# A change to a kernel

A Trainium2 kernel in raw Bass. Each change is traced through the code before it is run; then its result is given, and at the end why.

## The inputs

From the reference program:

~~~python
kernel_name = 'mk_seq_postln_d1_jaxref_r4_38a46f'
~~~

The reference program's inputs, by name, type and shape:

~~~text
L0_attn_hidden_states: float32 [2, 2048, 256]
L0_attn_Wq: float32 [256, 1024]
L0_attn_Wk: float32 [256, 128]
L0_attn_Wv: float32 [256, 128]
L0_attn_Wo: float32 [512, 256]
L0_ffn_fast_b: float32 [16, 16]
L0_ffn_w_fc: float32 [1024, 256]
L0_ffn_w_proj: float32 [256, 1024]
L0_ffn_u: float32 [1024, 16]
L0_ffn_v: float32 [16, 256]
L0_ffn_gate: float32 []
~~~

## The kernel

This version passes the check below. Parts that the changes do not touch are left out, as marked.

~~~python
from contextlib import ExitStack
import numpy as np
import concourse.bass as bass
from concourse import mybir
F32 = mybir.dt.float32
F32R = mybir.dt.float32r
ALU = mybir.AluOpType
ACT = mybir.ActivationFunctionType
AX_X = mybir.AxisListType.X
P = 128
BATCH, SEQ, HID = 2, 2048, 256
HEADS, KVH, D = 8, 2, 64
ROT = D // 4
FFN, RANK = 1024, 16
EPS = 1e-5
CHUNK = 512
NCH = SEQ // CHUNK
PAIRS = HEADS // 2
UNITS = NCH * PAIRS
STEPS = SEQ // P
HC = HID // P
KEYCH = SEQ // CHUNK
TILES = CHUNK // P
PASSES = TILES * KEYCH
JT = FFN // P
STAGES = NCH + UNITS
RING = 4
SLOTS = 4
LEAD = 4
CYCLES = STEPS // 2
HEAD = 7
RECIP_CYCLES = (1, 2, 3, 4)
PARTS = len(RECIP_CYCLES)
AHEAD = 3
PRIME = 4
def done(n):
    return n + PRIME
def attention_cycles(eng, emit):
    for i in range(HEAD):
        emit(0, i // CYCLES, i % CYCLES)
    with eng.Fori(0, NCH - 1) as c:
        for i in range(HEAD, HEAD + PAIRS * CYCLES):
            emit(c, i // CYCLES, i % CYCLES)
    for i in range(HEAD, PAIRS * CYCLES):
        emit(NCH - 1, i // CYCLES, i % CYCLES)
def first(c, p):
    return isinstance(c, int) and c == 0 and p == 0
def exists(c, p, ahead):
    return not (isinstance(c, int) and c == NCH - 1 and p + ahead >= PAIRS)
def layer_kernel(nc, x, xT, wq, wk, wv, wo, fast_bT, w_fc, w_proj, uT, v_lr, gate, tables, ident_in, out):
    ctx = ExitStack()
    with ctx:
        def sb(name, shape, dt=F32):
            return ctx.enter_context(nc.sbuf_tensor(name, shape, dt))
        def ps(name, shape):
            return ctx.enter_context(nc.psum_tensor(name, shape, F32))
        def sem(name):
            return ctx.enter_context(nc.semaphore(name))
# ... lines 59 to 61 left out
        wo_sb = sb("wo_sb", [P, PAIRS, HID])
# ... lines 63 to 65 left out
        ident = sb("ident", [P, P])
# ... lines 67 to 75 left out
        og = sb("og", [P, UNITS, CHUNK])
# ... lines 77 to 81 left out
        probs = sb("probs", [P, RING, 2 * CHUNK])
# ... lines 83 to 92 left out
        rstd = sb("rstd", [P, TILES])
        scales = sb("scales", [P, 3, JT + HC])
        probs_halves = probs[:, :, :].rearrange("p r (h n) -> p r h n", h=2)
        acc_halves = acc[:, :, :].rearrange("p r (h n) -> p r h n", h=2)
        table = [tables_sb[:, i, :, :] for i in range(2)] + [probs_halves[:, i, :, :] for i in range(2)]
        raw = [raw_sb[:, i, :] for i in range(2)] + [probs_halves[:, 2, i, :] for i in range(2)]
        rot = [rot_sb[:, i, :] for i in range(2)] + [probs_halves[:, 3, i, :] for i in range(2)]
        high = [high_sb[:, i, :] for i in range(2)] + [acc_halves[:, i, 0, :].bitcast(F32R) for i in range(2)]
        low = [low_sb[:, i, :] for i in range(2)] + [acc_halves[:, i, 1, :].bitcast(F32R) for i in range(2)]
        attnT = probs[:, 0, :].rearrange("p (h n) -> p h n", h=HC)
        y1 = probs[:, 1, :].rearrange("p (i c) -> p i c", c=HID)
        x1s = [probs[:, 2 + i, :].rearrange("p (i c) -> p i c", c=HID) for i in range(2)]
        x1_high = low_sb[:, :, :]
        x1_low = high_sb[:, :, :]
        w_high, w_low = [ka[:, i, :].rearrange("p (h n) -> p h n", h=HC) for i in range(2)]
        y2 = oge[:, 0:2, :].rearrange("p a (b c) -> p (a b) c", c=HID)
        xres = acc[:, 0, :].rearrange("p (i c) -> p i c", c=HID)
        yout = acc[:, 1, :].rearrange("p (i c) -> p i c", c=HID)
        relu_ring = [raw[0], raw[1]] + [v_sb[:, i * TILES:(i + 1) * TILES, :].rearrange("p i n -> p (i n)")
# ... lines 112 to 123 left out
        sc = ps("sc", [P, 4, CHUNK])
# ... lines 125 to 145 left out
        q_ready = sem("q_ready")
        v_ready = sem("v_ready")
        max_ready = sem("max_ready")
        mt_ready = sem("mt_ready")
        scores_ready = sem("scores_ready")
        pv_done = sem("pv_done")
        den_ready = sem("den_ready")
        gate_ready = sem("gate_ready")
        attn_ready = sem("attn_ready")
        tr_ready = sem("tr_ready")
        x1t_ready = sem("x1t_ready")
        ffn1_ready = sem("ffn1_ready")
        ffn2_ready = sem("ffn2_ready")
        w_rounded = sem("w_rounded")
        w_split = sem("w_split")
        x1t_split = sem("x1t_split")
        PE_SEMS = [q_ready, v_ready, max_ready, mt_ready, scores_ready, pv_done, den_ready, gate_ready,
                   attn_ready, tr_ready, x1t_ready, ffn1_ready, ffn2_ready]
        q_copied = sem("q_copied")
        v_copied = sem("v_copied")
        rounded = [sem(f"rounded{i}") for i in range(SLOTS)]
        probs_ready = sem("probs_ready")
        gate_copied = sem("gate_copied")
        o_copied = sem("o_copied")
        attn_copied = sem("attn_copied")
        x1t_copied = sem("x1t_copied")
        relu_done = sem("relu_done")
        std_done = sem("std_done")
        sq_rounded = sem("sq_rounded")
        ACT_SEMS = [q_copied, v_copied, *rounded, probs_ready, gate_copied, o_copied, attn_copied,
                    x1t_copied, relu_done, sq_rounded, std_done, w_rounded]
        maxed = sem("maxed")
        max8_done = sem("max8_done")
        m_copied = sem("m_copied")
        sum_b = sem("sum_b")
        den_used = sem("den_used")
        recip_done = sem("recip_done")
        ln_chain = sem("ln_chain")
        res_done = sem("res_done")
# ... lines 185 to 190 left out
        DVE_SEMS = [maxed, max8_done, m_copied, sum_b, den_used, recip_done, ln_chain, res_done, sq_split, y2_summed,
# ... lines 192 to 197 left out
        POOL_SEMS = [w_split, sum_a, og_step, squared, *rope_step, *low_done]
# ... lines 199 to 201 left out
        FRONT = [("q", 0, 0, "dve"), ("k", 0, 1, "dve"), ("k", 1, 2, "pool"), ("k", 2, 3, "pool"),
                 ("k", 3, 0, "pool"), ("q", 1, 1, "pool"), ("q", 2, 0, "pool")]
        PRO = len(FRONT)
        per_batch = [sum(f[2] == slot for f in FRONT) + (UNITS - AHEAD + slot) // 2 * (slot < 2) for slot in range(SLOTS)]
        def front(s):
            return FRONT[s][2], sum(f[2] == FRONT[s][2] for f in FRONT[:s])
        def behind(p, c):
            slot = (p + 1) % 2
            return slot, sum(f[2] == slot for f in FRONT) + c * (PAIRS // 2) + p // 2
        def uses(stage, b):
            return b * per_batch[stage[0]] + stage[1]
        def placed_before(stage, b, more=0):
            slot, local = stage
            local = local + more
            return 96 * (1 + local + b * per_batch[slot])
        def rope_cos(eng, stage, b):
            slot, i = stage[0], uses(stage, b)
            eng.wait_ge(rot_placed[slot], 32 * (i + 1))
            eng.wait_ge(tables_loaded[slot], 16 * (i + 1))
            eng.tensor_tensor(raw[slot], raw[slot], table[slot][:, 0, :], ALU.mult).then_inc(rope_step[slot], 1)
        def rope_sin(eng, stage, b):
            slot = stage[0]
            eng.tensor_tensor(rot[slot], rot[slot], table[slot][:, 1, :], ALU.mult).then_inc(rope_step[slot], 1)
        def rope_add(eng, stage, b):
            slot, i = stage[0], uses(stage, b)
            eng.wait_ge(rope_step[slot], done(3 * i + 2))
            eng.tensor_tensor(raw[slot], raw[slot], rot[slot], ALU.add).then_inc(rope_step[slot], 1)
        def rope_low(eng, stage, b):
            slot, i = stage[0], uses(stage, b)
            eng.wait_ge(rounded[slot], done(i + 1))
            eng.wait_ge(placed[slot], placed_before(stage, b))
            eng.tensor_tensor(low[slot], raw[slot], high[slot].bitcast(F32), ALU.subtract).then_inc(low_done[slot], 1)
        def add_exponentials(eng, ops, b, c, p, t, hd, summed, after=None):
# ... lines 235 to 247 left out
        FRONT_BANKS = [misc, ob[:, :]]
        MAX_PAIRS = [sc[:, 0:2, :], sc[:, 2:4, :]]
        def score_bank(k, hd):
            return trio[:, (2 * (k % 2) + hd) % 3, :]
        ROTARY_ROWS = slice(0, P, 4)
        block = ctx.enter_context(nc.Block())
        @block.sync
        def _(sp):
# ... lines 256 to 271 left out
            def load_tables(stage, b, chunk, rows=slice(None)):
                slot = stage[0]
                sp.wait_ge(low_done[slot], done(uses(stage, b)))
                sp.dma_start(table[slot][rows], tables[rows, bass.ds(chunk, 1), :, :].rearrange("p a b n -> p (a b) n"))\
                  .then_inc(tables_loaded[slot], 16)
            def swap_rows(stage, number, b):
                slot = stage[0]
                sp.wait_ge(q_copied, done(b * STAGES + number + 1))
                for to, frm in ((0, 4), (4, 0)):
                    sp.dma_start(rot[slot][to::8], raw[slot][frm::8]).then_inc(rot_placed[slot], 16)
            def place(stage, b, targets):
                slot = stage[0]
                sp.wait_ge(low_done[slot], done(uses(stage, b) + 1))
                for part, hd, dst in targets:
                    src = raw_words(part[slot][hd * D:(hd + 1) * D])
                    sp.dma_start(raw_words(dst), src).then_inc(placed[slot], 16)
            def k_targets(n):
                keys = slice(n * CHUNK, (n + 1) * CHUNK)
                return [t for g in range(KVH) for t in (
                    (high, g, ka[0:D, g, keys]), (low, g, ka[D:P, g, keys]), (high, g, kb[D:P, g, keys]))]
            def q_targets(slot):
                return [t for hd in range(2) for t in (
                    (high, hd, qa[0:D, slot, hd, :]), (high, hd, qa[D:P, slot, hd, :]), (low, hd, qb[D:P, slot, hd, :]))]
            def place_max(b, c, p):
                sp.wait_ge(m_copied, done(b * UNITS + c * PAIRS + p + 1))
                sp.dma_start(raw_words(qb[0:1, p % PAIRS, :, :]), raw_words(mrow[:, :])).then_inc(m_placed, 16)
            def step(b):
                def emit(c, p, y):
                    if y == 1 and has_q(c, p):
                        load_tables(behind(p, c), b, c + (p + AHEAD) // PAIRS, ROTARY_ROWS)
                    if y == 2 and behind_exists(c, p):
                        place(behind(p - 1, c), b, q_targets((p - 1 + AHEAD) % PAIRS))
                    if y == 2 and has_q(c, p):
                        swap_rows(behind(p, c), PRO + c * PAIRS + p, b)
                    if y == 6 and exists(c, p, 1):
                        place_max(b, c, p + 1)
                return emit
            for slot in range(2):
                load_tables((slot, 0), 0, 0)
            with sp.Fori(0, BATCH) as b:
                sp.wait_ge(ones_set, 4)
                sp.wait_ge(y2_summed, done(b * NCH))
                def front_tables(s):
                    load_tables(front(s), b, FRONT[s][1] if FRONT[s][0] == "k" else 0,
                                ROTARY_ROWS if FRONT[s][2] < 2 else slice(None))
                def front_swap(s):
                    swap_rows(front(s), s, b)
                def front_place(s):
                    what, n = FRONT[s][0:2]
                    place(front(s), b, k_targets(n) if what == "k" else q_targets(n))
# ... lines 322 to 341 left out
                attention_cycles(sp, step(b))
                def load_residual(c):
                    n = b * NCH + c
                    if c == 0:
                        sp.wait_ge(og_step, done(2 * UNITS * (b + 1)))
                    sp.wait_ge(res_done, done(n * TILES))
                    sp.dma_start(xres, x_tiles[:, n, :, :]).then_inc(xres_loaded, 16)
                load_residual(0)
                with sp.If(b < BATCH - 1):
                    sp.wait_ge(gate_ready, done((b + 1) * UNITS))
                    sp.dma_start(xT_sb[:, :, :], xT_v[:, :, SEQ:2 * SEQ]).then_inc(xT_loaded, 16)
                    for slot in range(2):
                        sp.dma_start(table[slot][ROTARY_ROWS], tables[ROTARY_ROWS, 0, :, :])\
                          .then_inc(tables_loaded[slot], 16)
                load_residual(1)
                for c in range(NCH):
                    n = b * NCH + c
                    sp.wait_ge(post_done, done(n + 1))
                    sp.dma_start(out_tiles[:, n, :, :], yout).then_inc(y_stored, 16)
                    if c + 2 < NCH:
                        load_residual(c + 2)
            sp.wait_ge(y_stored, 16 * (BATCH * NCH + 1))
        @block.tensor
        def _(pe):
            for s in PE_SEMS:
                pe.sem_inc(s, PRIME)
            pe.wait_ge(ffn_loaded, 16 * 6)
            nc.tensor.matmul(misc[0:RANK, 0:HID], fbT_sb, v_lr_sb, start=True, stop=True).then_inc(setup_pe, 1)
            pe.wait_ge(setup_act, 1)
            for j in range(JT):
                mm = nc.tensor.matmul(sc[:, j // 2, (j % 2) * HID:(j % 2 + 1) * HID],
                                      uT_sb[:, j * P:(j + 1) * P], bv_sb, start=True, stop=True)
            mm.then_inc(setup_pe, 1)
            pe.wait_ge(setup_dve, 1)
            banks = [mx[:, 0, :], mx[:, 1, :], ob[:, :], misc]
            for h in range(HC):
                for j in range(JT):
                    tr = nc.tensor.transpose(banks[2 * h + j // 4][:, (j % 4) * P:(j % 4 + 1) * P],
                                             wfc_w[:, j, h * P:(h + 1) * P], ident[:, :])
            tr.then_inc(setup_pe, 1)
            pe.wait_ge(setup_dve, 2)
            for j in range(JT):
# ... lines 384 to 388 left out
            for i in range(2):
                mm = nc.tensor.matmul(misc[i * D:(i + 1) * D, 0:HID], ones[:, :], wp_scale[:, :],
                                      start=True, stop=True)
            mm.then_inc(setup_pe, 1)
            pe.wait_ge(setup_act, 3)
            def project(w, col, chunk, semaphore, bank):
                for h in range(HC):
                    mm = nc.tensor.matmul(bank, w[:, h, col:col + P],
                                          xT_sb[:, h, bass.ds(chunk * CHUNK, CHUNK)],
                                          start=(h == 0), stop=(h == HC - 1))
                mm.then_inc(semaphore, 1)
            def v_group(g, b):
                if g >= 2:
                    pe.wait_ge(v_copied, done(b * TILES + g - 1))
                for i in range(TILES):
                    tile = g * TILES + i
                    for h in range(HC):
                        mm = nc.tensor.matmul(mx[:, g % 2, i * P:(i + 1) * P], xT_sb[:, h, tile * P:(tile + 1) * P],
                                              wv_sb[:, h, :], start=(h == 0), stop=(h == HC - 1))
                mm.then_inc(v_ready, 1)
            def pass_of_two_heads(banks, pair, j):
                queries = slice(j % TILES * P, (j % TILES + 1) * P)
                keys = slice(j // TILES * CHUNK, (j // TILES + 1) * CHUNK)
                nc.tensor.matmul(banks[:, 0, :], qa[0:D, pair, 0, queries], ka[0:D, pair // 2, keys],
                                 start=True, stop=True)
                return nc.tensor.matmul(banks[:, 1, :], qa[D:P, pair, 1, queries], kb[D:P, pair // 2, keys],
                                        start=True, stop=True)
            def row_max(b, c, p, j):
                unit = b * UNITS + c * PAIRS + p
                if j == 0 and not first(c, p):
                    stage = behind(p - AHEAD, c)
                    pe.wait_ge(placed[stage[0]], placed_before(stage, b, 1))
                pe.wait_ge(maxed, done(unit * PASSES + j - 1))
                pass_of_two_heads(MAX_PAIRS[j % 2], p % PAIRS, j).then_inc(max_ready, 1)
            def max_transpose(b, c, p, bank):
                pe.wait_ge(max8_done, done(b * UNITS + c * PAIRS + p + 1))
                nc.tensor.transpose(bank[0:2 * TILES, 0:P], max8[:, :], ident[:, :]).then_inc(mt_ready, 1)
# ... lines 426 to 441 left out
            def weighted_v(b, c, p, t):
                n = (b * UNITS + c * PAIRS + p) * STEPS + t
                kv = p % PAIRS // 2
                pe.wait_ge(probs_ready, done(2 * (n + 1)))
                if t == 0:
                    pe.wait_ge(o_copied, done(b * UNITS + c * PAIRS + p))
                for hd in range(2):
                    mm = nc.tensor.matmul(ob[hd * D:(hd + 1) * D, :], v_sb[:, t, kv * D:(kv + 1) * D],
                                          probs[:, t % RING, hd * CHUNK:(hd + 1) * CHUNK],
                                          start=(t == 0), stop=(t == STEPS - 1))
                mm.then_inc(pv_done, 1)
            def denominators(b, c, p, bank):
                unit = b * UNITS + c * PAIRS + p
                pe.wait_ge(sum_a, done((unit + 1) * STEPS))
                pe.wait_ge(sum_b, done((unit + 1) * STEPS))
                for hd in range(2):
                    mm = nc.tensor.matmul(bank[hd * D:(hd + 1) * D, :], ones[:, :],
                                          acc[:, p % 2, hd * CHUNK:(hd + 1) * CHUNK], start=True, stop=True)
                mm.then_inc(den_ready, 1)
            def step(b):
                def emit(c, p, y):
                    unit = b * UNITS + c * PAIRS + p
                    def look_ahead(j):
                        ahead = 1 + j // PASSES
                        if exists(c, p, ahead):
                            row_max(b, c, p + ahead, j % PASSES)
# ... lines 468 to 478 left out
                    if (y == 1 and not first(c, p)) or (y == 2 and has_q(c, p)) or (y == 6 and exists(c, p, 1)) or y == 7:
                        pe.wait_ge(probs_ready, done(2 * (unit * STEPS + 2 * y + 1)))
                    if y == 1 and not first(c, p):
                        denominators(b, c, p - 1, side)
# ... lines 483 to 485 left out
                        max_transpose(b, c, p + 1, side)
                    if y == 7:
                        project(wqg_sb, HEADS * D + p % PAIRS * P, c, gate_ready, side)
                    look_ahead(LEAD + 2 * y)
                    look_ahead(LEAD + 2 * y + 1)
                    weighted_v(b, c, p, 2 * y)
                    weighted_v(b, c, p, 2 * y + 1)
                return emit
            def output_projection(n, c):
                pe.wait_ge(attn_copied, done(n * HC))
                if c >= 2:
                    pe.wait_ge(x1t_split, done((n - 1) * HC))
                for h in range(HC):
                    for p in range(PAIRS):
                        mm = nc.tensor.matmul(sc[:, h, :], wo_sb[:, p, h * P:(h + 1) * P],
                                              og[:, c * PAIRS + p, :], start=(p == 0), stop=(p == PAIRS - 1))
                    mm.then_inc(attn_ready, 1)
            def output_transposes(n):
                pe.wait_ge(attn_copied, done((n + 1) * HC))
                pe.wait_ge(res_done, done(n * TILES))
                for i in range(TILES):
                    for h in range(HC):
                        tr = nc.tensor.transpose(sc[:, 2 + i // 2, (i % 2) * HID + h * P:(i % 2) * HID + (h + 1) * P],
                                                 attnT[:, h, i * P:(i + 1) * P], ident[:, :])
                    if i % 2:
                        tr.then_inc(tr_ready, 1)
            def x1_transposes(n, x1, attention_copies):
                pe.wait_ge(x1_done, done((n + 1) * TILES))
                pe.wait_ge(attn_copied, done(attention_copies))
                for h in range(HC):
                    for i in range(TILES):
                        tr = nc.tensor.transpose(sc[:, h, i * P:(i + 1) * P], x1[:, i, h * P:(h + 1) * P], ident[:, :])
                    tr.then_inc(x1t_ready, 1)
            def ffn_up(n):
                for j in range(JT):
                    if j >= 2:
                        pe.wait_ge(relu_done, done(n * JT + j - 1))
                    else:
                        pe.wait_ge(relu_done, done(n * JT))
                    for w, x1t in ((w_high, x1_high), (w_low, x1_high), (w_high, x1_low)):
                        for h in range(HC):
                            if j == 0 and w is w_high:
                                pe.wait_ge(x1t_copied if x1t is x1_high else x1t_split, done(n * HC + h + 1))
                            mm = nc.tensor.matmul(mx[:, j % 2, :], w[:, h, j * P:(j + 1) * P], x1t[:, h, :],
                                                  start=(w is w_high and x1t is x1_high and h == 0),
                                                  stop=(x1t is x1_low and h == HC - 1))
                    mm.then_inc(ffn1_ready, 1)
            def ffn_down(n, hidden_tiles):
                for j in hidden_tiles:
                    if j == 0:
                        pe.wait_ge(y2_done, done(n * TILES))
                    pe.wait_ge(sq_split, done(n * JT + j + 1))
                    for i in range(TILES):
                        bank = (ob if i < 2 else misc)[:, (i % 2) * HID:(i % 2 + 1) * HID]
                        for part in (sq_high, sq_low):
                            mm = nc.tensor.matmul(bank, part[:, j, i * P:(i + 1) * P], wpT[:, j, :],
                                                  start=(j == 0 and part is sq_high and i % 2 == 0),
                                                  stop=(j == JT - 1 and part is sq_low and i % 2 == 1))
                        if j == JT - 1 and i % 2:
                            mm.then_inc(ffn2_ready, 1)
            with pe.Fori(0, BATCH) as b:
                pe.wait_ge(xT_loaded, 16 * (b + 1))
                pe.wait_ge(y2_done, done(b * NCH * TILES))
                pe.wait_ge(weights_loaded, 16 * 4)
                def front_project(s):
                    what, n = FRONT[s][0:2]
                    if s >= 2:
                        pe.wait_ge(q_copied, done(b * STAGES + s - 1))
                    if what == "k":
                        project(wk_sb, 0, n, q_ready, FRONT_BANKS[s % 2])
                    else:
                        project(wqg_sb, n * P, 0, q_ready, FRONT_BANKS[s % 2])
                def front_pair(p, i):
                    pe.wait_ge(maxed, done((b * UNITS + p) * PASSES + (i - 1 if p or i else 0)))
                    pass_of_two_heads(MAX_PAIRS[i % 2], p, i).then_inc(max_ready, 1)
                def front_maxima(n):
                    s = [f[0:2] for f in FRONT].index(("k", n))
                    if n == 0:
                        pe.wait_ge(placed[0], placed_before(front(0), b, 1))
                    pe.wait_ge(placed[FRONT[s][2]], placed_before(front(s), b, 1))
                    for i in range(TILES * n, TILES * (n + 1)):
                        front_pair(0, i)
# ... lines 568 to 580 left out
                for i in range(2):
                    front_pair(1, i)
                pe.wait_ge(q_copied, done(b * STAGES + PRO))
                max_transpose(b, 0, 0, misc)
                for i in range(2, LEAD):
                    front_pair(1, i)
                pe.wait_ge(v_copied, done((b + 1) * TILES))
                attention_cycles(pe, step(b))
                pe.wait_ge(gate_copied, done((b + 1) * UNITS))
                denominators(b, NCH - 1, PAIRS - 1, misc)
                first_n = b * NCH
                output_projection(first_n, 0)
                output_transposes(first_n)
                output_projection(first_n + 1, 1)
                x1_transposes(first_n, x1s[0], (first_n + 2) * HC)
                pe.wait_ge(w_split, done(4 * (b + 1)))
                for c in range(NCH):
                    ffn_up(first_n + c)
                    if c + 1 < NCH:
                        output_transposes(first_n + c + 1)
                    if c + 2 < NCH:
                        if c + 2 == NCH - 1:
                            pe.wait_ge(og_step, done(2 * UNITS * (b + 1)))
                        output_projection(first_n + c + 2, c + 2)
                    ffn_down(first_n + c, range(JT - 2))
                    if c + 1 < NCH:
                        x1_transposes(first_n + c + 1, x1s[(c + 1) % 2], (first_n + min(c + 3, NCH)) * HC)
                    ffn_down(first_n + c, range(JT - 2, JT))
        @block.scalar
        def _(act):
            for s in ACT_SEMS:
                act.sem_inc(s, PRIME)
            act.wait_ge(setup_pe, 1)
            nc.scalar.activation(bv_sb, misc[0:RANK, 0:HID], ACT.Copy, scale=gate_sb[0:RANK, 0:1]).then_inc(setup_act, 1)
            act.wait_ge(setup_pe, 3)
            for h in range(HC):
# ... lines 617 to 624 left out
            def copy_stage(stage, number, b, in_front=False):
                slot = stage[0]
                if slot >= 2:
                    act.wait_ge(rot_cleared, b + 1)
                act.wait_ge(q_ready, done(b * STAGES + number + 1))
                act.wait_ge(low_done[slot], done(uses(stage, b)))
                bank = FRONT_BANKS[number % 2] if in_front else side
                nc.scalar.copy(raw[slot], bank).then_inc(q_copied, 1)
            def round_stage(stage, b):
                slot = stage[0]
                if slot >= 2:
                    act.wait_ge(y_stored, 16 * (NCH * b + 1))
                act.wait_ge(rope_step[slot], done(3 * uses(stage, b) + 3))
                act.wait_ge(placed[slot], placed_before(stage, b))
                nc.scalar.copy(high[slot], raw[slot]).then_inc(rounded[slot], 1)
            def copy_v(g, b):
                act.wait_ge(v_ready, done(b * TILES + g + 1))
                nc.scalar.copy(v_sb[:, g * TILES:(g + 1) * TILES, :],
                               mx[:, g % 2, :].rearrange("p (a c) -> p a c", a=TILES)).then_inc(v_copied, 1)
            def copy_o(b, c, p):
                unit = b * UNITS + c * PAIRS + p
                act.wait_ge(pv_done, done((unit + 1) * STEPS))
                act.wait_ge(og_step, done(2 * unit))
                nc.scalar.copy(o_sb, ob[:, :]).then_inc(o_copied, 1)
            def exponential(b, c, p, t):
                n = (b * UNITS + c * PAIRS + p) * STEPS + t
                for hd in range(2):
                    act.wait_ge(scores_ready, done(2 * n + hd + 1))
                    if hd == 0:
                        act.wait_ge(pv_done, done(n + 1 - RING))
                        act.wait_ge(sum_a, done(n + 1 - RING))
                        act.wait_ge(sum_b, done(n + 1 - RING))
                    nc.scalar.activation(probs[:, t % RING, hd * CHUNK:(hd + 1) * CHUNK], score_bank(t, hd), ACT.Exp,
                                         scale=float(D) ** -0.5).then_inc(probs_ready, 1)
            def step(b):
                def emit(c, p, y):
# ... lines 661 to 666 left out
                        round_stage(behind(p - 1, c), b)
                    if y == 2 and has_q(c, p):
                        copy_stage(behind(p, c), PRO + c * PAIRS + p, b)
                    if y == 7:
                        act.wait_ge(gate_ready, done(unit + 1))
                        act.wait_ge(og_step, done(2 * unit))
                        nc.scalar.activation(e_sb, side, ACT.Exp, scale=-1.0)
                        nc.scalar.copy(g_sb, side).then_inc(gate_copied, 1)
                return emit
            def copy_attention(n):
                act.wait_ge(tr_ready, done(2 * n))
                for h in range(HC):
                    act.wait_ge(attn_ready, done(n * HC + h + 1))
                    nc.scalar.copy(attnT[:, h, :], sc[:, h, :]).then_inc(attn_copied, 1)
            def deviation(count):
                act.wait_ge(var_ready, done(count + 1))
                nc.scalar.activation(std[:, :], var_eps[:, :], ACT.Sqrt).then_inc(std_done, 1)
            def copy_x1(n):
                act.wait_ge(ffn1_ready, done(n * JT))
                for h in range(HC):
                    act.wait_ge(x1t_ready, done(n * HC + h + 1))
                    nc.scalar.copy(x1_high[:, h, :], sc[:, h, :]).then_inc(x1t_copied, 1)
            def relu(n, j):
                act.wait_ge(sq_split, done(n * JT + j + 1 - len(relu_ring)))
                act.wait_ge(ffn1_ready, done(n * JT + j + 1))
                nc.scalar.activation(relu_ring[j % 4], mx[:, j % 2, :], ACT.Relu).then_inc(relu_done, 1)
            def round_square(n, j):
                if j == 0:
                    act.wait_ge(ffn2_ready, done(2 * n))
                act.wait_ge(squared, done(n * JT + j + 1))
                nc.scalar.copy(sq_high[:, j, :], relu_ring[j % 4]).then_inc(sq_rounded, 1)
            with act.Fori(0, BATCH) as b:
                act.wait_ge(y2_summed, done(b * NCH))
                def front_copy(s):
                    copy_stage(front(s), s, b, True)
                def front_round(s):
                    round_stage(front(s), b)
# ... lines 704 to 715 left out
                front_copy(6)
                copy_v(3, b)
                front_round(5)
                front_round(6)
                attention_cycles(act, step(b))
                copy_o(b, NCH - 1, PAIRS - 1)
                for q in range(4):
                    h, cols = q // 2, slice(q % 2 * CHUNK, (q % 2 + 1) * CHUNK)
                    nc.scalar.copy(w_high[:, h, cols], wfcT[:, h, cols]).then_inc(w_rounded, 1)
                copy_attention(b * NCH)
                deviation(2 * b * NCH)
                copy_attention(b * NCH + 1)
                for c in range(NCH):
                    n = b * NCH + c
                    copy_x1(n)
                    for j in range(JT + 1):
                        if j < JT:
                            relu(n, j)
                        if j >= 1:
                            round_square(n, j - 1)
                        if j == JT // 2 and c >= 1:
                            deviation(2 * n)
                    if c + 1 < NCH:
                        deviation(2 * n + 1)
                    if c + 2 < NCH:
                        copy_attention(n + 2)
                deviation(2 * (b + 1) * NCH - 1)
        @block.gpsimd
        def _(pool):
            for s in POOL_SEMS:
                pool.sem_inc(s, PRIME)
            def gate_factor(b, c, p):
                unit = b * UNITS + c * PAIRS + p
                pool.wait_ge(recip_done, done(PARTS * (unit + 1)))
                nc.gpsimd.tensor_tensor(e_sb, e_sb, g_sb, ALU.mult).then_inc(og_step, 1)
            def gated(b, c, p):
                unit = b * UNITS + c * PAIRS + p
                pool.wait_ge(og_step, done(2 * unit + 1))
                pool.wait_ge(o_copied, done(unit + 1))
                nc.gpsimd.tensor_tensor(og[:, c * PAIRS + p, :], o_sb, e_sb, ALU.mult)\
                  .then_inc(og_step, 1)
            def step(b):
                def emit(c, p, y):
                    add_exponentials(pool, nc.gpsimd, b, c, p, 2 * y, 0, sum_a, sum_b)
                    add_exponentials(pool, nc.gpsimd, b, c, p, 2 * y + 1, 0, sum_a, sum_b)
                    if y == 1 and behind_exists(c, p):
                        rope_low(nc.gpsimd, behind(p - 1, c), b)
                    if y == 3 and has_q(c, p):
                        rope_cos(nc.gpsimd, behind(p, c), b)
                    if y == 4 and has_q(c, p):
                        rope_sin(nc.gpsimd, behind(p, c), b)
                    if y == 5 and not first(c, p):
                        gate_factor(b, c, p - 1)
                    if y == 6 and not first(c, p):
                        gated(b, c, p - 1)
                    if y == 7 and has_q(c, p):
                        rope_add(nc.gpsimd, behind(p, c), b)
                return emit
            nc.gpsimd.memset(qb[0:D, :, :, :].bitcast(F32), 0.0).then_inc(ones_set, 1)
            with pool.Fori(0, BATCH) as b:
                pool.wait_ge(y_stored, 16 * (NCH * b + 1))
                for s in range(PRO):
                    if FRONT[s][3] == "pool":
                        rope_cos(nc.gpsimd, front(s), b)
                        rope_sin(nc.gpsimd, front(s), b)
                        rope_add(nc.gpsimd, front(s), b)
                        rope_low(nc.gpsimd, front(s), b)
                attention_cycles(pool, step(b))
                for q in range(4):
                    h, cols = q // 2, slice(q % 2 * CHUNK, (q % 2 + 1) * CHUNK)
                    pool.wait_ge(w_rounded, done(4 * b + q + 1))
                    nc.gpsimd.tensor_tensor(w_low[:, h, cols], wfcT[:, h, cols], w_high[:, h, cols].bitcast(F32),
                                            ALU.subtract).then_inc(w_split, 1)
                gate_factor(b, NCH - 1, PAIRS - 1)
                gated(b, NCH - 1, PAIRS - 1)
                with pool.Fori(0, NCH) as c:
                    n = b * NCH + c
                    for j in range(JT):
                        pool.wait_ge(relu_done, done(n * JT + j + 1))
                        square = relu_ring[j % 4]
                        nc.gpsimd.tensor_tensor(square, square, square, ALU.mult).then_inc(squared, 1)
        @block.vector
        def _(dve):
# ... lines 799 to 806 left out
            def link(ins):
                chain[0] += 1
                ins.then_inc(ln_chain, 1)
                dve.wait_ge(ln_chain, done(chain[0]))
            full, half, neg = scales[:, 0, :], scales[:, 1, :], scales[:, 2, :]
            def thresholds(cols, w, count):
                link(nc.vector.tensor_reduce(full[:, cols], w, AX_X, ALU.add, apply_absolute_value=True))
                link(nc.vector.tensor_scalar(full[:, cols], full[:, cols], 1.0 / count, 1e-5, ALU.mult, ALU.max))
                nc.vector.tensor_scalar(half[:, cols], full[:, cols], 0.5, None, ALU.mult)
                link(nc.vector.tensor_scalar(neg[:, cols], full[:, cols], -0.5, None, ALU.mult))
            def below(dst, w, q):
                return nc.vector.tensor_scalar(dst, w, neg[:, q:q + 1], None, ALU.is_lt)
            def above_less_below(dst, w, q):
                return nc.vector.scalar_tensor_tensor(out=dst, in0=w, scalar=half[:, q:q + 1], in1=dst,
                                                      op0=ALU.is_gt, op1=ALU.subtract)
# ... lines 822 to 845 left out
            def two_columns(p, j):
                column = j % TILES * KEYCH + j // TILES
                return maxp[:, p % 2, column:column + PASSES + 1:PASSES]
            def reduce_max(b, c, p, j):
                unit = b * UNITS + c * PAIRS + p
                if j == 0:
                    dve.wait_ge(max8_done, done(unit - 1))
                dve.wait_ge(max_ready, done(unit * PASSES + j + 1))
                nc.vector.tensor_reduce(two_columns(p, j), MAX_PAIRS[j % 2], AX_X, ALU.max).then_inc(maxed, 1)
            def final_max(b, c, p):
                unit = b * UNITS + c * PAIRS + p
                dve.wait_ge(maxed, done((unit + 1) * PASSES))
                dve.wait_ge(mt_ready, done(unit))
                nc.vector.tensor_reduce(max8[:, :], maxp[:, p % 2, :].rearrange("p (q k) -> p q k", k=KEYCH),
                                        AX_X, ALU.max).then_inc(max8_done, 1)
            def copy_max(b, c, p, bank):
                unit = b * UNITS + c * PAIRS + p
                dve.wait_ge(mt_ready, done(unit + 1))
                dve.wait_ge(m_placed, 16 * (unit + 1))
                nc.vector.tensor_scalar(mrow[:, :], bank[0:2 * TILES, 0:P], -1.0, None, ALU.mult)\
                  .then_inc(m_copied, 1)
            def fold_denominator(b, c, p, bank):
                unit = b * UNITS + c * PAIRS + p
                dve.wait_ge(den_ready, done(unit + 1))
                dve.wait_ge(gate_copied, done(unit + 1))
                nc.vector.scalar_tensor_tensor(out=e_sb, in0=e_sb, scalar=1.0, in1=bank,
                                               op0=ALU.add, op1=ALU.mult).then_inc(den_used, 1)
            def reciprocal(b, c, p, q):
                unit, cols = b * UNITS + c * PAIRS + p, slice(q * CHUNK // PARTS, (q + 1) * CHUNK // PARTS)
                if q == 0:
                    dve.wait_ge(den_used, done(unit + 1))
                nc.vector.reciprocal(e_sb[:, cols], e_sb[:, cols]).then_inc(recip_done, 1)
            def step(b):
                def emit(c, p, y):
                    def look_ahead(j):
                        ahead = 1 + j // PASSES
                        if exists(c, p, ahead):
                            reduce_max(b, c, p + ahead, j % PASSES)
                            if j == PASSES - 1:
                                final_max(b, c, p + 1)
# ... lines 886 to 896 left out
            LN_LINKS = 2 * TILES + 2
            setup_links = chain[0]
            def variances(count, src):
                base = setup_links + count * LN_LINKS
                end = TILES - 1
                nc.vector.bn_stats(stats[:, 0, :], src[:, 0, :]).then_inc(ln_chain, 1)
                for i in range(end):
                    dve.wait_ge(ln_chain, done(base + 2 * i + 1))
                    nc.vector.bn_stats(stats[:, i + 1, :], src[:, i + 1, :]).then_inc(ln_chain, 1)
                    nc.vector.bn_aggr(mv[:, i, :], stats[:, i, :]).then_inc(ln_chain, 1)
                dve.wait_ge(ln_chain, done(base + 2 * end + 1))
                nc.vector.tensor_scalar_add(var_eps[:, 0:end], mv[:, 0:end, 1], EPS).then_inc(ln_chain, 1)
                nc.vector.bn_aggr(mv[:, end, :], stats[:, end, :]).then_inc(ln_chain, 1)
                dve.wait_ge(ln_chain, done(base + 2 * TILES + 1))
                nc.vector.tensor_scalar_add(var_eps[:, end:TILES], mv[:, end:TILES, 1], EPS).then_inc(var_ready, 1)
            def normalise(count, src, dst, signal):
                dve.wait_ge(std_done, done(count + 1))
                nc.vector.reciprocal(rstd[:, :], std[:, :]).then_inc(ln_chain, 1)
                dve.wait_ge(ln_chain, done(setup_links + (count + 1) * LN_LINKS))
                for i in range(TILES):
                    last = nc.vector.tensor_scalar(dst[:, i, :], src[:, i, :], mv[:, i, 0:1], rstd[:, i:i + 1],
                                                   ALU.subtract, ALU.mult)
                    if signal is not None:
                        last.then_inc(signal, 1)
                return last
            def first_norm(n, c, count):
                dve.wait_ge(xres_loaded, 16 * (n + 1))
                for i in range(TILES):
                    if i % 2 == 0:
                        dve.wait_ge(tr_ready, done(2 * n + i // 2 + 1))
                    nc.vector.tensor_tensor(y1[:, i, :], sc[:, 2 + i // 2, (i % 2) * HID:(i % 2 + 1) * HID],
                                            xres[:, i, :], ALU.add).then_inc(res_done, 1)
                dve.wait_ge(res_done, done((n + 1) * TILES))
                variances(count, y1)
                normalise(count, y1, x1s[c % 2], x1_done)
            def second_sum(n, c, count):
                for i in range(TILES):
                    if i % 2 == 0:
                        dve.wait_ge(ffn2_ready, done(2 * n + i // 2 + 1))
                    bank = (ob if i < 2 else misc)[:, (i % 2) * HID:(i % 2 + 1) * HID]
                    nc.vector.tensor_tensor(y2[:, i, :], bank, wp_scale[:, :], ALU.mult).then_inc(y2_done, 1)
                for i in range(TILES):
                    dve.wait_ge(y2_done, done(n * TILES + i + 1))
                    last = nc.vector.tensor_tensor(y2[:, i, :], y2[:, i, :], x1s[c % 2][:, i, :], ALU.add)
                last.then_inc(y2_summed, 1)
                dve.wait_ge(y2_summed, done(n + 1))
                variances(count, y2)
            def second_norm(n, count):
                dve.wait_ge(y_stored, 16 * (n + 1))
                normalise(count, y2, yout, None).then_inc(post_done, 1)
            def split_x1(n):
                dve.wait_ge(ffn1_ready, done(n * JT))
                for h in range(HC):
                    dve.wait_ge(x1t_copied, done(n * HC + h + 1))
                    nc.vector.tensor_tensor(x1_low[:, h, :], sc[:, h, :], x1_high[:, h, :].bitcast(F32),
                                            ALU.subtract).then_inc(x1t_split, 1)
            def split_square(n, j):
                dve.wait_ge(sq_rounded, done(n * JT + j + 1))
                nc.vector.tensor_tensor(sq_low[:, j, :], relu_ring[j % 4], sq_high[:, j, :].bitcast(F32),
                                        ALU.subtract).then_inc(sq_split, 1)
            with dve.Fori(0, BATCH) as b:
                nc.vector.memset(probs[:, 3, :], 0.0).then_inc(rot_cleared, 1)
                def front_reduce(p, i):
                    if i == 0:
                        dve.wait_ge(max8_done, done(b * UNITS + p - 1))
                    dve.wait_ge(max_ready, done((b * UNITS + p) * PASSES + i + 1))
                    nc.vector.tensor_reduce(two_columns(p, i), MAX_PAIRS[i % 2], AX_X, ALU.max).then_inc(maxed, 1)
# ... lines 964 to 974 left out
                for i in range(LEAD):
                    front_reduce(1, i)
                    if i == 0:
                        copy_max(b, 0, 0, misc)
                attention_cycles(dve, step(b))
                fold_denominator(b, NCH - 1, PAIRS - 1, misc)
                for q in range(PARTS):
                    reciprocal(b, NCH - 1, PAIRS - 1, q)
                count = 2 * NCH * b
                first_norm(b * NCH, 0, count)
                for c in range(NCH):
                    n = b * NCH + c
                    split_x1(n)
                    if c >= 1:
                        second_sum(n - 1, c - 1, count + 2 * c)
                    for j in range(JT):
                        split_square(n, j)
                        if j == JT // 2 - 1 and c >= 1:
                            second_norm(n - 1, count + 2 * c)
                    if c + 1 < NCH:
                        first_norm(n + 1, c + 1, count + 2 * c + 1)
                second_sum((b + 1) * NCH - 1, NCH - 1, count + 2 * NCH - 1)
                second_norm((b + 1) * NCH - 1, count + 2 * NCH - 1)
def has_q(c, p):
    return not (isinstance(c, int) and c == NCH - 1 and p >= 1)
def behind_exists(c, p):
    return not first(c, p) and has_q(c, p - 1)
def raw_words(ap):
    return ap.bitcast(F32)
def head_order():
    half, rest = ROT // 2, list(range(ROT, D))
    order = []
    for i in range(half):
        order += [i] + rest[6 * i:6 * i + 3] + [half + i] + rest[6 * i + 3:6 * i + 6]
    return np.array(order)
def rotary_tables():
    inv = (np.float32(1) / np.power(10000.0, np.arange(0, ROT, 2) / ROT).astype(np.float32)).astype(np.float32)
    angle = (np.arange(SEQ, dtype=np.float32)[None, :] * inv[:, None]).astype(np.float64)
    cos, sin = np.ones((P, SEQ), np.float32), np.zeros((P, SEQ), np.float32)
    for base in (0, D):
        first_half, second_half = slice(base, base + D, 8), slice(base + 4, base + D, 8)
        cos[first_half] = cos[second_half] = np.cos(angle)
        sin[first_half], sin[second_half] = -np.sin(angle), np.sin(angle)
    return np.stack([t.reshape(P, NCH, CHUNK) for t in (cos, sin)], axis=2)
def kernel(**inputs):
# ... lines 1020 to 1034 left out
    aps = {k: nc.dram_tensor(f"in_{k}", v.shape, mybir.dt.from_np(v.dtype), kind="ExternalInput").ap()
           for k, v in arrays.items()}
    out = nc.dram_tensor("out_y", (BATCH * SEQ, HID), F32, kind="ExternalOutput").ap()
# ... lines 1038 to 1041 left out
~~~

## The check

Each version is built for the chip and then run in the instruction-level simulator with its race detector on. The run must end, and the outputs must be finite and agree with the reference within bounds. A version can fail by a data race, a semaphore race, a deadlock, NaN or inf, wrong values, a read of memory that it has not written, or a refusal by the build. The simulator fills memory that was never written with NaN and refuses most reads of bytes that still belong to an earlier tile.

## Change 1, to the kernel above

~~~diff
--- before.py
+++ after.py
@@ -99,7 +99,6 @@
         rot = [rot_sb[:, i, :] for i in range(2)] + [probs_halves[:, 3, i, :] for i in range(2)]
         high = [high_sb[:, i, :] for i in range(2)] + [acc_halves[:, i, 0, :].bitcast(F32R) for i in range(2)]
         low = [low_sb[:, i, :] for i in range(2)] + [acc_halves[:, i, 1, :].bitcast(F32R) for i in range(2)]
-        attnT = probs[:, 0, :].rearrange("p (h n) -> p h n", h=HC)
         y1 = probs[:, 1, :].rearrange("p (i c) -> p i c", c=HID)
         x1s = [probs[:, 2 + i, :].rearrange("p (i c) -> p i c", c=HID) for i in range(2)]
         x1_high = low_sb[:, :, :]
@@ -152,7 +151,6 @@
         den_ready = sem("den_ready")
         gate_ready = sem("gate_ready")
         attn_ready = sem("attn_ready")
-        tr_ready = sem("tr_ready")
         x1t_ready = sem("x1t_ready")
         ffn1_ready = sem("ffn1_ready")
         ffn2_ready = sem("ffn2_ready")
@@ -160,19 +158,18 @@
         w_split = sem("w_split")
         x1t_split = sem("x1t_split")
         PE_SEMS = [q_ready, v_ready, max_ready, mt_ready, scores_ready, pv_done, den_ready, gate_ready,
-                   attn_ready, tr_ready, x1t_ready, ffn1_ready, ffn2_ready]
+                   attn_ready, x1t_ready, ffn1_ready, ffn2_ready]
         q_copied = sem("q_copied")
         v_copied = sem("v_copied")
         rounded = [sem(f"rounded{i}") for i in range(SLOTS)]
         probs_ready = sem("probs_ready")
         gate_copied = sem("gate_copied")
         o_copied = sem("o_copied")
-        attn_copied = sem("attn_copied")
         x1t_copied = sem("x1t_copied")
         relu_done = sem("relu_done")
         std_done = sem("std_done")
         sq_rounded = sem("sq_rounded")
-        ACT_SEMS = [q_copied, v_copied, *rounded, probs_ready, gate_copied, o_copied, attn_copied,
+        ACT_SEMS = [q_copied, v_copied, *rounded, probs_ready, gate_copied, o_copied,
                     x1t_copied, relu_done, sq_rounded, std_done, w_rounded]
         maxed = sem("maxed")
         max8_done = sem("max8_done")
@@ -356,10 +353,10 @@
                 load_residual(1)
                 for c in range(NCH):
                     n = b * NCH + c
+                    if c + 2 < NCH:
+                        load_residual(c + 2)
                     sp.wait_ge(post_done, done(n + 1))
                     sp.dma_start(out_tiles[:, n, :, :], yout).then_inc(y_stored, 16)
-                    if c + 2 < NCH:
-                        load_residual(c + 2)
             sp.wait_ge(y_stored, 16 * (BATCH * NCH + 1))
         @block.tensor
         def _(pe):
@@ -492,26 +489,17 @@
                     weighted_v(b, c, p, 2 * y + 1)
                 return emit
             def output_projection(n, c):
-                pe.wait_ge(attn_copied, done(n * HC))
-                if c >= 2:
-                    pe.wait_ge(x1t_split, done((n - 1) * HC))
-                for h in range(HC):
-                    for p in range(PAIRS):
-                        mm = nc.tensor.matmul(sc[:, h, :], wo_sb[:, p, h * P:(h + 1) * P],
-                                              og[:, c * PAIRS + p, :], start=(p == 0), stop=(p == PAIRS - 1))
-                    mm.then_inc(attn_ready, 1)
-            def output_transposes(n):
-                pe.wait_ge(attn_copied, done((n + 1) * HC))
                 pe.wait_ge(res_done, done(n * TILES))
                 for i in range(TILES):
-                    for h in range(HC):
-                        tr = nc.tensor.transpose(sc[:, 2 + i // 2, (i % 2) * HID + h * P:(i % 2) * HID + (h + 1) * P],
-                                                 attnT[:, h, i * P:(i + 1) * P], ident[:, :])
+                    for p in range(PAIRS):
+                        mm = nc.tensor.matmul(sc[:, 2 + i // 2, (i % 2) * HID:(i % 2 + 1) * HID],
+                                              og[:, c * PAIRS + p, i * P:(i + 1) * P], wo_sb[:, p, :],
+                                              start=(p == 0), stop=(p == PAIRS - 1))
                     if i % 2:
-                        tr.then_inc(tr_ready, 1)
-            def x1_transposes(n, x1, attention_copies):
+                        mm.then_inc(attn_ready, 1)
+            def x1_transposes(n, x1):
                 pe.wait_ge(x1_done, done((n + 1) * TILES))
-                pe.wait_ge(attn_copied, done(attention_copies))
+                pe.wait_ge(x1t_split, done(n * HC))
                 for h in range(HC):
                     for i in range(TILES):
                         tr = nc.tensor.transpose(sc[:, h, i * P:(i + 1) * P], x1[:, i, h * P:(h + 1) * P], ident[:, :])
@@ -590,21 +578,18 @@
                 denominators(b, NCH - 1, PAIRS - 1, misc)
                 first_n = b * NCH
                 output_projection(first_n, 0)
-                output_transposes(first_n)
                 output_projection(first_n + 1, 1)
-                x1_transposes(first_n, x1s[0], (first_n + 2) * HC)
+                x1_transposes(first_n, x1s[0])
                 pe.wait_ge(w_split, done(4 * (b + 1)))
                 for c in range(NCH):
                     ffn_up(first_n + c)
-                    if c + 1 < NCH:
-                        output_transposes(first_n + c + 1)
                     if c + 2 < NCH:
                         if c + 2 == NCH - 1:
                             pe.wait_ge(og_step, done(2 * UNITS * (b + 1)))
                         output_projection(first_n + c + 2, c + 2)
                     ffn_down(first_n + c, range(JT - 2))
                     if c + 1 < NCH:
-                        x1_transposes(first_n + c + 1, x1s[(c + 1) % 2], (first_n + min(c + 3, NCH)) * HC)
+                        x1_transposes(first_n + c + 1, x1s[(c + 1) % 2])
                     ffn_down(first_n + c, range(JT - 2, JT))
         @block.scalar
         def _(act):
@@ -673,11 +658,6 @@
                         nc.scalar.activation(e_sb, side, ACT.Exp, scale=-1.0)
                         nc.scalar.copy(g_sb, side).then_inc(gate_copied, 1)
                 return emit
-            def copy_attention(n):
-                act.wait_ge(tr_ready, done(2 * n))
-                for h in range(HC):
-                    act.wait_ge(attn_ready, done(n * HC + h + 1))
-                    nc.scalar.copy(attnT[:, h, :], sc[:, h, :]).then_inc(attn_copied, 1)
             def deviation(count):
                 act.wait_ge(var_ready, done(count + 1))
                 nc.scalar.activation(std[:, :], var_eps[:, :], ACT.Sqrt).then_inc(std_done, 1)
@@ -722,9 +702,7 @@
                 for q in range(4):
                     h, cols = q // 2, slice(q % 2 * CHUNK, (q % 2 + 1) * CHUNK)
                     nc.scalar.copy(w_high[:, h, cols], wfcT[:, h, cols]).then_inc(w_rounded, 1)
-                copy_attention(b * NCH)
                 deviation(2 * b * NCH)
-                copy_attention(b * NCH + 1)
                 for c in range(NCH):
                     n = b * NCH + c
                     copy_x1(n)
@@ -737,8 +715,6 @@
                             deviation(2 * n)
                     if c + 1 < NCH:
                         deviation(2 * n + 1)
-                    if c + 2 < NCH:
-                        copy_attention(n + 2)
                 deviation(2 * (b + 1) * NCH - 1)
         @block.gpsimd
         def _(pool):
@@ -919,13 +895,14 @@
                     if signal is not None:
                         last.then_inc(signal, 1)
                 return last
-            def first_norm(n, c, count):
+            def first_sum(n):
                 dve.wait_ge(xres_loaded, 16 * (n + 1))
                 for i in range(TILES):
                     if i % 2 == 0:
-                        dve.wait_ge(tr_ready, done(2 * n + i // 2 + 1))
+                        dve.wait_ge(attn_ready, done(2 * n + i // 2 + 1))
                     nc.vector.tensor_tensor(y1[:, i, :], sc[:, 2 + i // 2, (i % 2) * HID:(i % 2 + 1) * HID],
                                             xres[:, i, :], ALU.add).then_inc(res_done, 1)
+            def first_norm(n, c, count):
                 dve.wait_ge(res_done, done((n + 1) * TILES))
                 variances(count, y1)
                 normalise(count, y1, x1s[c % 2], x1_done)
@@ -981,10 +958,13 @@
                 for q in range(PARTS):
                     reciprocal(b, NCH - 1, PAIRS - 1, q)
                 count = 2 * NCH * b
+                first_sum(b * NCH)
                 first_norm(b * NCH, 0, count)
                 for c in range(NCH):
                     n = b * NCH + c
                     split_x1(n)
+                    if c + 1 < NCH:
+                        first_sum(n + 1)
                     if c >= 1:
                         second_sum(n - 1, c - 1, count + 2 * c)
                     for j in range(JT):
~~~

### Trace

**Step 1. The diff, hunk by hunk.**
- The view `attnT` (probs slot 0) goes.
- `tr_ready` and `attn_copied` go, along with their places in `PE_SEMS` and `ACT_SEMS`.
- Sync: `load_residual(c + 2)` moves ahead of the `post_done` wait and the store of `yout`. It touches `xres` = acc slot 0.
- `output_projection`: og becomes the stationary operand and `wo_sb[:, p, :]` the moving one. The output goes to `sc` banks 2 and 3, the wait is `res_done`, and `attn_ready` rises after i = 1 and i = 3.
- `output_transposes` goes. `x1_transposes` now waits on `x1t_split` instead of `attn_copied`.
- The PE tail drops the transpose calls.
- ACT: `copy_attention` and its three calls go.
- DVE: `first_norm` is split. `first_sum(n + 1)` runs right after `split_x1(n)`.

**Step 2. Operands and arithmetic of the new matmul.** The stationary operand `og[:, c * PAIRS + p, i * P:(i + 1) * P]` is 128×128. The moving `wo_sb[:, p, :]` is 128×256, and both are F32. The output is og.T @ wo, [128 queries, 256 hidden]. The old route built wo.T @ og and transposed it into `(i % 2) * HID + h * P`. The new columns `(i % 2) * HID:(i % 2 + 1) * HID` hold the same values. 256 fp32 is half a bank, so the size is legal.

**Step 3. Does the second group in a bank spoil the first?** Groups i = 0 and i = 1 share bank 2. The `start=(p == 0)` of i = 1 clears written-bits over the bank. The Trainium skill, on PSUM, says that this clears bits and not data, and that only two groups open at once suffer. Group 0 has had its p = 3 matmul before group 1 starts, so its sum is kept.

**Step 4. Count of `attn_ready`.** It was two per n (HC = 2) and is two per n now. `first_sum` waits `done(2 * n + i // 2 + 1)`: for n = 0, i = 0 this is 5, reached when bank 2 is whole; for i = 2 it is 6, when bank 3 is whole. For n = 7, i = 2 it is 20, and 4 + 16 = 20. DVE reads bank 2 while PE writes bank 3, which is a different bank.

**Step 5. Can banks 2 and 3 be overwritten too early?** `pe.wait_ge(res_done, done(n * TILES))` holds projection n until all four adds of n−1 are complete. At the batch's first n, the older users are the maxima in `sc[:, 2:4, :]`. The last unit's pass 15 is issued at y = 5 of the preceding pair (4 + 10 + 1 = 15). At y = 6 `max_transpose` waits `max8_done`, and `final_max` first waits for all `maxed` of that unit. PE therefore has proof that the reads ended, before `output_projection(first_n, 0)`.

**Step 6. og before its read.** Projections 0 to 2 read units 0–11 of the batch. PE has waited `gate_copied` for all units, and ACT gave the last of these after `og_step >= done(2 * unit)`, which covers every earlier unit. Projection 3 keeps its `og_step` wait.

**Step 7. Banks 0 and 1.** The projection no longer writes them. `x1_transposes(n)` needs the ACT copy and the DVE subtraction of n−1 over. `x1t_split >= done(n * HC)` is the completion of both halves of n−1, and `split_x1` itself waits `x1t_copied` for each half, so both readers are covered. For n = 0 the target is 4, the primed value. For n = 4 it is 12, all of batch 0. The maxima's reads of banks 0 and 1 were closed in step 5. At the next batch, `y2_done` on PE follows `first_norm`'s `res_done` wait and `split_x1` on DVE.

**Step 8. y1 against its earlier accesses.** `first_sum(first_n)` writes probs slot 1. The attention readers are PE, Pool and DVE: `denominators` for the last pair waits full `sum_a` and `sum_b`, and the PE reads precede the projection on a queue whose matmuls complete in program order (skill, TensorE). `attn_ready` carries all of that. For `first_sum(n + 1)`, could `normalise` of n still be reading y1? Before it, `split_x1(n)` waits `x1t_copied`, which follows `x1t_ready`, which follows PE's `x1_done` wait for all four tiles. Those reads are finished.

**Step 9. y1 read after write.** `first_norm` still begins with `dve.wait_ge(res_done, done((n + 1) * TILES))`, so the sums are visible when `bn_stats` reads them. The order of `variances` and `normalise` is unchanged (first n, second n−1, first n+1), so the `ln_chain` numbers and ACT's `deviation` order still agree.

**Step 10. xres loads.** One buffer: load n waits `res_done` of n−1, whose adds waited `xres_loaded` for n−1. One load is in flight at a time. Acc slot 1 (`yout`) is not touched by the move, and `second_norm` still waits `y_stored`.

**Step 11. Does moving `first_sum` close a cycle?** First trip, DVE c = 0: `split_x1(0)`, then `first_sum(1)`. It needs projection 1, issued before `x1_transposes(first_n)`, and xres 1, loaded after `first_sum(0)`. Projection 2 on PE, after `ffn_up(0)`, waits `first_sum(1)`. `ffn_up(0)` needs ReLUs, which need `sq_split` from DVE after that sum; nothing there looks back at PE's later work.

Middle trip, c = 1: `first_sum(2)` needs xres 2. Sync issues it after `first_sum(1)` and, in the moved order, before waiting `post_done` of 0. `second_norm(0)` comes later on DVE in this same trip, so the old sync order would have locked; the move answers it. `second_sum(0)` then needs `ffn_down(0)`'s last two tiles, which PE issues after `x1_transposes(1)`, itself released by `first_norm(1)` of trip 0.

Trip c = 2: `first_sum(3)` needs load 3, behind the store of 0; `post_done` of 0 came in trip 1. Projection 3 was issued in PE's trip 1 after `first_sum(2)`. At c = 3 there is no sum and no load. Batch 2 repeats this with n = 4 to 7.

**Step 12. Waits lost with the removed blocks.** `copy_attention` held ACT on `tr_ready` and `attn_ready`. ACT's next actions are `deviation`, which waits `var_ready`, and `copy_x1`, which waits `ffn1_ready` and `x1t_ready`. `x1t_ready` comes after PE's placement waits, so overwriting `low_sb` is ordered. Probs slot 0 is simply idle in the tail; next batch's table load still waits `y2_summed`.

**Step 13. Names and unseen lines.** No printed use of `attnT`, `tr_ready`, `attn_copied` or `output_transposes` remains. Parts of add_exponentials, emit, kernel, scores and step are left out.

**Step 14. Weighing.** No fault was found. The riskiest new access is `first_sum(n + 1)` reading xres and overwriting y1 early; the `x1t_copied` wait in `split_x1` orders the overwrite, and the moved `load_residual(c + 2)` keeps the load from locking. The forecast is that the version passes.

Verdict before the run: it passes the check (chance of passing: 94 in 100).

### Result

The version passed the check.

## Why change 1 passed

A near version failed with a data race:

~~~text
PsumBankConflict: PSUM bank conflict (core 0): DVE READ(sc) and the earlier PE WRITE(sc) both use PSUM bank 2, partitions 0-31, and nothing orders them: the earlier instruction is PE instruction #2251 and engine DVE is only synchronized with PE instructions through #2247.
Prior Instruction I-3393 :  PE Matmult out=[dt.float32@sc_set+1280:[[2048, 128], [1, 256]]] in=[dt.float32@wo_sb_set+768:[[1024, 128], [1, 256]], dt.float32@og_set+1664:[[8192, 128], [1, 128]]] start_tensor_calc=False stop_tensor_calc=True tile_size=(128, 128) tile_position=(0, 0)  update:S[attn_ready]++1
[cut]
~~~

From that version to this one:

~~~diff
--- before.py
+++ after.py
@@ -496,5 +496,6 @@
                                               og[:, c * PAIRS + p, i * P:(i + 1) * P], wo_sb[:, p, :],
                                               start=(p == 0), stop=(p == PAIRS - 1))
-                    mm.then_inc(attn_ready, 1)
+                    if i % 2:
+                        mm.then_inc(attn_ready, 1)
             def x1_transposes(n, x1):
                 pe.wait_ge(x1_done, done((n + 1) * TILES))
@@ -898,5 +899,6 @@
                 dve.wait_ge(xres_loaded, 16 * (n + 1))
                 for i in range(TILES):
-                    dve.wait_ge(attn_ready, done(n * TILES + i + 1))
+                    if i % 2 == 0:
+                        dve.wait_ge(attn_ready, done(2 * n + i // 2 + 1))
                     nc.vector.tensor_tensor(y1[:, i, :], sc[:, 2 + i // 2, (i % 2) * HID:(i % 2 + 1) * HID],
                                             xres[:, i, :], ALU.add).then_inc(res_done, 1)
~~~

The easiest place to break was the handover of `sc` banks 2 and 3 from PE to DVE. Tiles i = 0 and 1 are the two halves of bank 2, tiles 2 and 3 of bank 3. The Trainium skill's PSUM page sets the rule: PE writes and VectorE reads must be kept apart by bank and quadrant, not by address. Here `if i % 2:` lets `mm.then_inc(attn_ready, 1)` fire only when a bank is whole, and DVE waits `done(2 * n + i // 2 + 1)`, 5 then 6 for n = 0.

The near version incremented after every tile and waited `done(n * TILES + i + 1)`. Its message names the write at `sc_set+1280`, the second half of bank 2, with `og_set+1664` (unit 3, i = 1) and `wo_sb_set+768` (p = 3). That is PE instruction #2251; DVE was synchronized only through #2247, four matmuls earlier, which fits the end of tile 0's group. The DVE read is likely the add of tile 0. The original kernel had the same per-bank increment, on `tr_ready`.

The early `first_sum(n + 1)` does not lock, because `load_residual(c + 2)` now precedes the `post_done` wait.

On a chip. No chip run of this version is shown, and a pass in the simulator leaves that open.

The trace in hindsight. The forecast was right. Step 4 decided it: `attn_ready` rises twice per n, and the DVE reads bank 2 only after both its tiles are complete; the near version's message confirms this is the line that matters. The recounted targets 5, 6 and 20 hold, as do 4 and 12 for `x1t_split`. Step 11's order also holds: with the old sync order, load 2 would wait for `post_done` of 0, which DVE gives only after `first_sum(2)`; that lock was not run. Step 5 leans on `max_transpose` at y = 6, whose guard is partly left out.

To carry over. When a matmul's output moves so that several tiles share a PSUM bank, check that the count its reader waits for is reached only after the last write to that bank, not after each tile.
